# A change to a kernel

A Trainium2 kernel in raw Bass. Each change is traced through the code before it is run; then its result is given, and at the end why.

## The inputs

The reference program's inputs, by name, type and shape:

~~~text
L0_attn_x: float32 [2, 1024, 512]
L0_attn_Wq: float32 [512, 512]
L0_attn_bq: float32 [512]
L0_attn_Wk: float32 [128, 512]
L0_attn_bk: float32 [128]
L0_attn_Wv: float32 [128, 512]
L0_attn_bv: float32 [128]
L0_attn_Wo: float32 [512, 512]
L0_attn_bo: float32 [512]
L0_ffn_gate_w: float32 [1408, 512]
L0_ffn_up_w: float32 [1408, 512]
L0_ffn_down_w: float32 [512, 1408]
L0_ffn_gate_s: float32 [1408]
L0_ffn_up_s: float32 [1408]
L0_ffn_down_s: float32 [512]
~~~

## The kernel

This version passes the check below. Parts that the changes do not touch are left out, as marked.

~~~python
import itertools
from contextlib import ExitStack
import numpy as np
import concourse.bass as bass
import concourse.mybir as mybir
F32 = mybir.dt.float32
F32R = mybir.dt.float32r
BF16 = mybir.dt.bfloat16
ALU = mybir.AluOpType
ACT = mybir.ActivationFunctionType
AX = mybir.AxisListType
B, T, D = 2, 1024, 512
NKV, HD, F = 8, 16, 1408
KT = D // 128
# ... lines 15 to 21 stand in the diff
NC_ = 16 * len(KPART)
class Count:
    def __init__(self, sem):
        self.sem, self.v, self.after = sem, 0, {}
    def next(self, key=None, n=1):
        self.v += n
        self.after[key] = self.v
        return self.sem, n
    def at(self, key=None):
        return self.sem, self.after.get(key, 1)
class Once:
    def __init__(self, e):
        self.e, self.passed = e, {}
    def wait_ge(self, sem, value):
        if value > self.passed.get(sem, 0):
            self.passed[sem] = value
            self.e.wait_ge(sem, value)
# ... lines 39 to 47 left out
def post_ln_layer(nc, xT_d, x_d, wqk_d, wv_d, bqk_d, bv_d, wo_d, bo_d, wf_d, gs_d, us_d, ds_d,
# ... lines 49 to 54 left out
    with ExitStack() as ctx:
        def sb(name, shape, dt=F32):
            return ctx.enter_context(nc.sbuf_tensor(name, shape, dt))
        base_wo = 32 * ((nc.sbuf_base + 31) // 32)
        wo = sb("wo", [128, KT, 512])
        x1a = sb("x1a", [128, 8, 512])
        base_x = 32 * ((nc.sbuf_base + 31) // 32)
        x1b = sb("x1b", [128, 8, 512])
        ds = sb("ds", [128, 512])
        bv = sb("bv", [128, 128])
        bqk = sb("bqk", [128, 5])
        gs = sb("gs", [128, FI])
        us = sb("us", [128, FI])
        ident = sb("ident", [128, 128])
        half = sb("half", [128, 8])
# ... lines 70 to 76 stand in the diff
        rn = sb("rn", [128, 64])
        lowb = sb("lowb", [128, 1])
        ones = sb("ones", [128, 1])
        flag = sb("flag", [1, 8], mybir.dt.int32)
        base_a = nc.sbuf_base
        A = sb("A", [128, 17152])
        wqk = A[:, 0:2560].rearrange("p (m k c) -> p m k c", m=5, k=KT)
        wv = A[:, 2560:3072].rearrange("p (k c) -> p k c", k=KT)
        xT = A[:, 3072:7168].rearrange("p (h k t) -> p h k t", h=2, k=KT)
        cosT = A[:, 7168:8192]
        sinT = A[:, 8192:9216]
        qraw = [A[:, 9216 + 1024 * i:10240 + 1024 * i] for i in range(2)]
        qrots = [A[:, 11264 + 1024 * i:12288 + 1024 * i] for i in range(2)]
# ... lines 90 to 98 stand in the diff
        hi_r = [at(f"hi_r{i}", base_a - base + 4 * (11264 + 1024 * i), [128, 1024], F32R) for i in range(2)]
        lo_r = [at(f"lo_r{i}", base_a - base + 4 * (9216 + 1024 * i), [128, 1024], F32R) for i in range(2)]
        in_a = lambda c: base_a - base + 4 * c
        xl = at("xl", in_a(3072), [128, 2, KT, 512], F32R)
        xh = [at(f"xh{j}", in_a(13824 + 512 * j) if j < 6 else 86656 + 2048 * (j - 6), [128, 512], F32R)
              for j in range(8)]
        wl = [at(f"wl{m}", in_a(512 * m), [128, KT, 128], F32R) for m in range(5)]
        wh = [at(f"wh{m}", p, [128, KT, 128], F32R)
              for m, p in enumerate((84608, in_a(2048), in_a(0), in_a(512), 82560))]
        xh0 = [at(f"xh0{j}", 66176 + 2048 * j, [128, 512], F32R) for j in range(8)]
        xl0 = [at(f"xl0{j}", base_x - base + 2048 * j, [128, 512], F32R) for j in range(8)]
        wh0 = {m: at(f"wh0{m}", 82560 + 4096 * (m - 1), [128, KT, 128], F32R) for m in (1, 2, 3)}
        wl0 = {m: at(f"wl0{m}", 84608 + 4096 * (m - 1), [128, KT, 128], F32R) for m in (1, 2, 3)}
        ath = [at(f"ath{k}", in_a(3072 + 1024 * k), [128, 1024], F32R) for k in range(KT)]
        atl = [at(f"atl{k}", 66176 + 4096 * k, [128, 1024], F32R) for k in range(KT)]
        woh = at("woh", in_a(13824), [128, KT, 512], F32R)
        wol = at("wol", base_wo - base, [128, KT, 512], F32R)
        o = 0
        Qt, Kt = [], []
        for i in range(3):
# ... lines 119 to 126 stand in the diff
        o += 2208
        pvs = [Bn[:, o + 512 * i:o + 512 * i + 512] for i in range(2)]
        o += 1024
        AT = [Bn[:, o + 1024 * i:o + 1024 * i + 1024] for i in range(6)]
        o += 6144
        RB = Bn[:, o:o + 1024]
        o += 1024
        assert o == NB_
        PSA = ctx.enter_context(nc.psum_tensor("PSA", [128, 4, 512], F32))
        PS2 = ctx.enter_context(nc.psum_tensor("PS2", [128, 3, 512], F32))
        PV = ctx.enter_context(nc.psum_tensor("PV", [128, 512], F32))
        sg = [at("sg0", 8192, [128, 512])[:, :], at("sg1", 28672, [128, 512])[:, :]]
        hTx = [[at(f"hT{p}{i}", 2048 * (2 * i + j), [128, 512], F32R) for j, p in enumerate("hl")] for i in range(2)]
        x1Tx = [[at(f"x1T{p}{n}", o + 8192 * j, [128, KT, 512], F32R) for j, p in enumerate("hl")]
                for n, o in enumerate((12288, 32 * ((base_a + 8223) // 32) - base))]
        hTz = [[at(f"hz{p}{i}", (12288 + 4096 * i if i < 4 else in_a(12800 + 1024 * (i - 4))) + 2048 * j, [128, 512], F32R)
                for j, p in enumerate("hl")] for i in range(KEPT)]
# ... lines 144 to 149 left out
        woh1 = [at(f"woh1{k}", p, [128, 512], F32R)
                for k, p in enumerate((in_a(6160), in_a(6672), 90752, 92800))]
# ... lines 152 to 161 left out
        def bank(i):
            return PS2[:, i, :] if i < 3 else PV[:, :]
# ... lines 164 to 192 left out
        pe_score, pe_pv, pe_out = count("pe_score"), count("pe_pv"), count("pe_out")
        pe_flag, pe_turn, pe_gate, pe_down = count("pe_flag"), count("pe_turn"), count("pe_gate"), count("pe_down")
        act_ev, act_hi, act_pick = count("act_ev"), count("act_hi"), count("act_pick")
        act_split, act_exp, act_pv = count("act_split"), count("act_exp"), count("act_pv")
# ... lines 197 to 206 left out
        pool_low, pool_ve, pool_add = count("pool_low"), count("pool_ve"), count("pool_add")
        U = 16 * NG
        SPLIT = U - 12
        HELD = 4 * FI - KEPT
        stream = [(n, qt, g) for n in range(NG) for qh in range(2) for qt in range(4 * qh, 4 * qh + 4)
# ... lines 212 to 215 left out
                    (0, 6): (1, "rope"), (0, 10): (1, "h0"), (0, 12): (1, "h1"), (0, 13): (1, "out")}
        for at_u, j in project_at.items():
            u0 = 16 * at_u[0] + at_u[1] + 8
            rope_end.update({divmod(u0, 16): (j, "h0"), divmod(u0 + 2, 16): (j, "h1"), divmod(u0 + 3, 16): (j, "out")})
        values_at = (2, 10)
        out_at = {(10, 2): 0, (10, 10): 1, (11, 2): 2, (11, 10): 3}
        norm_at = {(10, 10): 0, (11, 2): 1, (11, 10): 2}
        recip_at = {(2, 13): 0, (4, 13): 1, (6, 5): 2, (8, 5): 3, (10, 5): 4, (12, 5): 5, (14, 5): 6}
        divide_at = {divmod(16 * n + v + 6, 16): kc for (n, v), kc in recip_at.items()}
        gather_at = {(n, {0: 13}.get(n, 5)): n + 2 for n in range(NG - 2)}
        x_at = {(part // 2, 8 * (part % 2)): (0, part) for part in range(4)}
        x_at.update({(2 + part // 2, 5 + 8 * (part % 2)): (1, part) for part in range(4)})
        ffn_at, low_at = {}, {}
        for i in range(FI):
            ffn_at.setdefault(divmod((181, 184, 189, 192, 204, 205, 207, 209, 221, 223, 228)[i], 16), []).append(i)
# ... lines 231 to 240 stand in the diff
            return hh >= 1
        def apart(hh):
            return 1 <= hh < 2 * NG - 1
        def low_max(hh):
            return (pool_ms if apart(hh) else dve_ms).at(("low", hh))
        def whole(hh):
            if joined(hh):
                return [dve_ms.at(("join", hh))]
# ... lines 249 to 270 stand in the diff
                order = [("turn", 0), ("turn", 1), 0, 1, *range(3, FI + 6), ("out", 0), ("out", 1), FI + 6,
                         ("out", 2), ("out", 3), *range(FI + 7, 4 * FI)]
            else:
                order = [("turn", 0), ("turn", 1)]
                for q in range(4 * FI):
                    tb, i = divmod(q, FI)
                    order += [q, *([("out", 2 * q - 6), ("out", 2 * q - 5)] if q in (3, 4) else ())]
                    order += [("turn", 2 * tb + 2 + (i == 6))] if i in (4, 6) and tb < 3 else []
            slots = {what: (513 + j) % 2 for j, what in enumerate(order)}
            if x:
                slots["turn", 1] = slots["turn", 0]
            return slots
        def stays(x):
            return HELD if x else 4 * FI - 2
        def gate_pairs(x, tb, i, j, k):
            if x:
                return [(wr[i][j][:, 128 * k:128 * k + 128], t[:, k, :]) for t in x1Tx[tb % 2]]
# ... lines 288 to 294 stand in the diff
        def steps_done(u):
            return min(2 * LEAD + 16 + 2 * (u + 1), len(stream))
        def tensor(e):
            w = Once(e)
            bank_free, slot_free = [None] * 6, [None] * 3
            first_half_free = [None] * 3
            def clear(point):
                if point:
                    w.wait_ge(*point)
            def product(ps, b, m, h, k, first, last, done=None):
                if b == 0 and m in (0, 4):
                    w.wait_ge(*landed[f"wq{m}"].at())
                    w.wait_ge(*landed[f"xT{h}{k}"].at())
                    pairs = [(wqk[:, m, k, :], xT[:, h, k, :])]
                elif b == 0:
# ... lines 310 to 317 left out
                for i, (v, t) in enumerate(pairs):
                    end = i == len(pairs) - 1
                    op = e.matmul(ps, v, t, start=first and i == 0, stop=last and end)
# ... lines 321 to 326 left out
            def pick(i, h, m0, ps, point):
                w.wait_ge(*point)
                w.wait_ge(*act_pick.at("sel"))
                c = slice(512 * h, 512 * h + 512)
# ... lines 331 to 333 left out
            def project_half(j, h, i, ks):
                b, m = jobs[j]
                clear(bank_free[i])
# ... lines 337 to 339 left out
                if ks[-1] == KT - 1:
                    bank_free[i] = act_ev.at((b, m, h))
            def value_rows(b, t, i, ks=range(KT)):
# ... lines 343 to 349 left out
                clear(bank_free[i])
                c = slice(128 * (t % 4), 128 * (t % 4) + 128)
                for k in ks:
                    op = e.matmul(bank(i)[:, c], xT[:, h, k, c], wv[:, k, :], start=(k == 0), stop=(k == KT - 1))
                if t % 4 == 3 and k == KT - 1:
                    op.then_inc(*pe_val.next((b, h)))
                    bank_free[i] = dve_val.at((b, h))
            def maxima_half(j):
                if j >= 2 * len(stream):
                    return
                k, h = divmod(j, 2)
                n, qt, g = stream[k]
                s = slot_of(k)
                clear(first_half_free[s] if h == 0 and first_half_free[s] else slot_free[s])
                if h == 0:
                    if n == 0:
                        for point in first_rows[qt // 4]:
                            w.wait_ge(*point)
                    else:
                        w.wait_ge(*rows_in[n % 3].at(n))
                p = 64 * (g // 2)
                op = e.matmul(slot_pair(s)[:, h, :], Qt[n % 3][p:p + NC_, g % 2, 128 * qt:128 * qt + 128],
                              Kt[n % 3][p:p + NC_, 512 * h:512 * h + 512], start=True, stop=True)
                if h == 0 and by_halves(k):
                    op.then_inc(*pe_max.next((k, 0)))
                if h == 1:
# ... lines 376 to 386 stand in the diff
                    for point in first_rows[qh]:
                        w.wait_ge(*point)
# ... lines 389 to 399 stand in the diff
                if kt == 0:
                    w.wait_ge(*dve_val.at((b, 1)))
                    if u == 0:
                        clear(bank_free[3])
# ... lines 404 to 415 stand in the diff
                    ps = banks[j]
                    clear(frees[j])
                    c = slice(128 * t, 128 * t + 128)
                    for k in range(KT):
                        if b == 0:
                            w.wait_ge(*pool_split.at(("at", k)))
                            w.wait_ge(*pool_split.at(("wo", k)))
                            pairs = [(ath[k][:, c], woh[:, k, :]), (atl[k][:, c], woh[:, k, :]),
                                     (ath[k][:, c], wol[:, k, :])]
                        elif x:
                            w.wait_ge(*dve_parts.at(("rows", k)))
                            w.wait_ge(*dve_parts.at(("out", k)))
                            pairs = [(ath1[k][:, c], woh1[k][:, :]), (atl1[k][:, c], woh1[k][:, :]),
                                     (ath1[k][:, c], wol[:, k, :])]
                        else:
# ... lines 431 to 433 left out
                        for i, (t_, v) in enumerate(pairs):
# ... lines 435 to 457 left out
            def gate_products(x, q, first, last):
# ... lines 459 to 471 left out
                for j, k, m in steps[first:last]:
                    if x and q == 2 and (k, m) == (0, 0):
                        w.wait_ge(*act_exp.at(4 * U - 3 + j))
# ... lines 475 to 477 left out
                if last >= len(steps):
# ... lines 479 to 481 left out
            def down_tile(x, q, t, done):
# ... lines 483 to 489 left out
                for m, (v, t_) in enumerate(pairs):
# ... lines 491 to 494 left out
            def down(x, q):
                tb, i = divmod(q, FI)
                if q == 0:
                    w.wait_ge(*act_exp.at(4 * U - 1))
# ... lines 499 to 501 left out
                for t in range(4):
                    if i == 0 and tb > 0:
                        w.wait_ge(*dve_z.at((x, "scale", tb - 1, t)))
                    down_tile(x, q, t, pe_down.next((x, q)) if t == 3 else None)
            def feed_forward(x):
                series = fill_series() if x else {}
                done = 0
                bank_free[4], bank_free[5] = first_half_free[0], slot_free[0]
                for u in range(SPLIT, U):
                    for g in crosswise:
                        scores(u, g)
                    if x and u in (SPLIT, SPLIT + 2):
                        turn_rows(x, 0, (u - SPLIT) // 2)
                    for _ in range(series.get(u, 0)):
                        gate_products(x, 0, done, done + 1)
                        done += 1
                    weigh(u - 1)
                slot_free[0], first_half_free[0] = bank_free[5], None
                if x:
                    gate_products(x, 1, 0, 4)
                weigh(U - 1)
# ... lines 523 to 544 left out
                rows = range(stays(x), 4 * FI)
                order = [(t, q) for t in range(2) for q in rows[:-1]] + [(t, 4 * FI - 1) for t in range(2)]
                for t, q in order + [(t, q) for t in (2, 3) for q in rows]:
                    down_tile(x, q, t, pe_down.next((x, "last", t)) if q == 4 * FI - 1 else None)
            w.wait_ge(*pool_one.at("first"))
            for _ in range(2):
                e.matmul(PV[:, :], Vflat[:, 0:128], Vflat[:, 0:512], start=True, stop=True)
# ... lines 552 to 568 left out
            bank_free[2] = dve_pick.at(("q", 0, 1))
            halves = itertools.count()
            def advance(times):
                for _ in range(times):
                    maxima_half(next(halves))
            def pick_last(a):
                clear(bank_free[3])
                pick(1, 1, 2 + 2 * a, bank(3), pool_cs.at("lo"))
                bank_free[3] = act_pick.at(("q", 1, a))
            for k in range(8 + LEAD):
                advance(4)
# ... lines 580 to 594 left out
                    j, h = ((0, 1), (1, 0), (1, 1))[(k - 6) // 2]
                    project_half(j, h, (2, 3)[h], (2 * (k % 2), 2 * (k % 2) + 1))
            bank_free[0] = bank_free[1] = dve_max[2].at(20)
            def background(u):
                at_u, pair = divmod(u, 16), free_banks(u)
                if at_u in project_at:
                    for h, i in enumerate(pair):
                        project_half(project_at[at_u], h, i, (0, 1, 2, 3))
                if at_u == values_at:
                    for t in range(8):
                        value_rows(1, t, pair[t // 4])
                if at_u in out_at:
                    t2 = out_at[at_u]
                    out_project(False, 0, t2, [bank(i) for i in pair], [bank_free[i] for i in pair])
                    for j, i in enumerate(pair):
# ... lines 610 to 624 stand in the diff
                    w.wait_ge(*dve_flag.at("flag"))
            v0 = [c.v for c in counts]
            start = dict(w.passed), list(bank_free), list(slot_free)
            low_bits = e.value_load(flag[0:1, 0:1])
            with e.If(low_bits < 1):
                feed_forward(True)
            for c, v in zip(counts, v0):
                c.v = v
            w.passed, bank_free[:], slot_free[:] = start
            with e.Else():
                feed_forward(False)
        def scalar(e):
            w = Once(e)
            def load(dst, src, name):
                e.dma_start(dst, src).then_inc(*landed[name].next(n=16))
# ... lines 640 to 662 left out
                    e.copy(xh0[j][:, :], xT[:, h, k, :]).then_inc(*act_split.next(("x0", h, k)))
            def evacuate_raw(j, h, i):
                b, m = jobs[j]
                w.wait_ge(*pe_proj.at((b, m, h)))
                w.wait_ge(*landed["bqk"].at())
                if j < 2:
                    w.wait_ge(*parts_out[j].at((0, (4, 0)[j])))
                    w.wait_ge(*pe_pick.at(((0, 1, 0), (1, 1, 4))[j]))
                else:
                    w.wait_ge(*parts_out[j % 2].at(jobs[j - 2]))
                e.activation(qraw[j % 2][:, 512 * h:512 * h + 512], bank(i), ACT.Identity, bias=bqk[:, m:m + 1]).then_inc(
                    *act_ev.next((b, m, h)))
            def round_half(j, h):
                c = slice(512 * h, 512 * h + 512)
                w.wait_ge(*pool_rope.at((j, "rope")))
# ... lines 678 to 689 stand in the diff
                    w.wait_ge(*pe_pv.at(u))
                    if h >= 2:
                        w.wait_ge(*num_out[h % 2].at(h - 2))
                    e.copy(pvs[h % 2], PV[:, :]).then_inc(*act_pv.next(h))
            def turn_rows(x, tb, pair):
                s = ffn_slots(x)["turn", 2 * tb + pair]
                w.wait_ge(*pe_turn.at((x, tb, pair)))
                w.wait_ge(*pe_score.at(64 * (NG - 1) - 1))
                free_of_attention()
                if tb >= 2:
                    w.wait_ge(*pe_gate.at((x, (tb - 1) * FI - 1)))
                for j in range(2):
                    c0 = 256 * pair + 128 * j
                    e.copy(x1Tf[tb % 2][:, :, c0:c0 + 128],
                           PSA[:, 2 * s + j, :].rearrange("p (k c) -> p k c", k=KT)).then_inc(
                        *act_x.next(("turn", tb, pair)))
            def free_of_attention():
                w.wait_ge(*pe_pv.at(U - 1))
                w.wait_ge(*num_out[0].at(2 * NG - 2))
                w.wait_ge(*num_out[1].at(2 * NG - 1))
            def gate(x, q):
# ... lines 711 to 713 left out
                w.wait_ge(*pe_score.at(64 * NG - 1))
                if q >= 2:
                    w.wait_ge(*(dve_h if x else dve_gate).at((x, q - 2)))
                e.activation(sg[q % 2], gate_bank(x, q, 0), ACT.Silu, scale=gs[:, i:i + 1]).then_inc(
# ... lines 718 to 734 left out
            def round_rows(k):
# ... lines 736 to 739 left out
                e.copy(ath1[k][:, :], AT[(4 + k) % 6]).then_inc(*act_parts.next(("rows", k)))
# ... lines 741 to 746 left out
            def feed_forward(x):
                for u in range(SPLIT, U):
                    for g in crosswise:
                        exponent(u, g)
                    finish(u - 1)
                finish(U - 1)
# ... lines 753 to 788 left out
            place(Kt[0][0:NC_, 0:512], PSA[0:NC_, 0, :], pe_pick.at((0, 0, 0)), ("k", 0))
            place(Kt[0][64:64 + NC_, 0:512], PSA[64:64 + NC_, 0, :], pe_pick.at((0, 0, 0)), ("k", 0))
            round_first(0, 1, dve_rope.at((0, 1)))
            evacuate_last()
            place(Qt[0][:, 0, 0:512], bank(0), pe_pick.at((1, 0, 2)), ("q", 0, 0))
            place(Kt[0][0:NC_, 512:1024], PSA[0:NC_, 1, :], pe_pick.at((0, 1, 0)), ("k", 1))
            swap_last()
            round_w(2)
            round_first(1, 1, pool_cs.at("rope"))
            round_w(3)
            evacuate_raw(0, 0, 2)
            for a in range(2):
                place(Qt[0][:, a, 512:1024], bank(3), pe_pick.at((1, 1, 2 + 2 * a)), ("q", 1, a))
            evacuate_raw(0, 1, 3)
            evacuate_raw(1, 0, 2)
            evacuate_raw(1, 1, 3)
            for u in range(SPLIT):
                at_u = divmod(u, 16)
                for g in range(4):
                    exponent(u, g)
# ... lines 809 to 816 stand in the diff
                    w.wait_ge(*dve_flag.at("flag"))
            v0, passed = [c.v for c in counts], dict(w.passed)
            low_bits = e.value_load(flag[0:1, 0:1])
            with e.If(low_bits < 1):
                feed_forward(True)
            for c, v in zip(counts, v0):
                c.v = v
            w.passed = passed
            with e.Else():
                feed_forward(False)
        def vector(e):
            w = Once(e)
            before_ln = []
            def turn_pairs(i, h):
                raw, qrot, cos, sin = cols_of(i, h)
# ... lines 832 to 844 left out
            def low_first(i, h):
                c = slice(512 * h, 512 * h + 512)
# ... lines 847 to 860 left out
            def maximum(k, halves=(0, 1)):
                if k >= len(stream):
                    return
                s, hh = slot_of(k), k // 16
                g, qt = stream[k][2], stream[k][1]
# ... lines 866 to 868 left out
                if by_halves(k):
                    for h in halves:
                        w.wait_ge(*pe_max.at((k, 0) if h == 0 else k))
                        col = nmx[:, hh % 2, c0 + 16 * (h == 0):c0 + 16 * (h == 0) + 1]
                        e.tensor_reduce(col, slot_pair(s)[:, h, :], AX.X, ALU.max, negate=True).then_inc(
                            *dve_max[s].next((k, 0) if h == 0 else k))
                else:
                    w.wait_ge(*pe_max.at(k))
                    e.tensor_reduce(nmx[:, hh % 2, c0:c0 + 1], slot_pair(s), AX.XY, ALU.max, negate=True).then_inc(
                        *dve_max[s].next(k))
                if 1 in halves and k % 16 == 15:
                    if joined(hh):
                        join_max(hh)
                    if not apart(hh):
                        split_max(hh)
                        turn_max(hh)
# ... lines 885 to 894 stand in the diff
                for point in whole(hh):
                    w.wait_ge(*point)
                if hh >= 1:
                    w.wait_ge(*dve_ms.at(("turn", hh - 1)))
                e.tensor_copy(msp[:, 0:16], top).then_inc(*dve_ms.next(("high", hh)))
                w.wait_ge(*dve_ms.at(("high", hh)))
                e.tensor_tensor(msp[:, 16:32], top, msp[:, 0:16].bitcast(F32), ALU.subtract).then_inc(
                    *dve_ms.next(("low", hh)))
            def turn_max(hh):
                w.wait_ge(*low_max(hh))
                if hh >= 2:
                    w.wait_ge(*max_out[hh % 2].at(hh - 2))
                e.transpose(mrow[:, hh % 2, :], msp[:, :].bitcast(F32)).then_inc(*dve_ms.next(("turn", hh)))
            def reciprocal(kc):
                w.wait_ge(*den_in.at(kc))
# ... lines 910 to 912 left out
            def measure_rows(src, points, key):
                for point in points + before_ln:
                    w.wait_ge(*point)
                for j, row in enumerate(src):
# ... lines 917 to 920 left out
            def scale_rows(rows, key, done, done_key):
                w.wait_ge(*pool_ve.at(("pow", key)))
                for j, row in enumerate(rows):
# ... lines 924 to 932 left out
            def add_rows(x, b, t2, banks):
                for j, row in enumerate(rows_of(b, t2)):
# ... lines 935 to 937 left out
            def turn_rows(tb, pair):
                s = ffn_slots(True)["turn", 2 * tb + pair]
                w.wait_ge(*pe_score.at(64 * (NG - 1) - 1))
# ... lines 941 to 967 left out
            def free_of_attention():
                w.wait_ge(*act_exp.at(4 * U - 1))
                w.wait_ge(*pe_pv.at(U - 1))
# ... lines 971 to 991 left out
            def low_rows(k):
                w.wait_ge(*act_parts.at(("rows", k)))
                e.tensor_tensor(atl1[k][:, :], AT[(4 + k) % 6], ath1[k][:, :].bitcast(F32), ALU.subtract).then_inc(
                    *dve_parts.next(("rows", k)))
# ... lines 996 to 999 left out
            def scale_down(x, tb):
# ... lines 1001 to 1006 left out
                for t in range(4):
                    if tb >= 1:
                        w.wait_ge(*out_out[t // 2].at((x, tb - 1)))
                    e.tensor_tensor(zz(x, t), bank(t), ds[:, :], ALU.mult).then_inc(*dve_z.next((x, "scale", tb, t)))
            def add_x1(x, tb):
                for t in range(4):
                    w.wait_ge(*dve_z.at((x, "scale", tb, t)))
# ... lines 1014 to 1016 left out
            def last_scale(x, t):
                w.wait_ge(*pe_down.at((x, "last", t)))
                w.wait_ge(*out_out[t // 2].at((x, 2)))
                e.tensor_tensor(zz(x, t), bank(t), ds[:, :], ALU.mult).then_inc(*dve_z.next((x, "scale", 3, t)))
                if t == 3:
                    w.wait_ge(*dve_z.at((x, "scale", 3, t)))
                    e.tensor_tensor(zz(x, t), zz(x, t), x1[1][:, 4 + t, :], ALU.add).then_inc(*dve_z.next((x, "last", t)))
            def last_measure(x, t):
                w.wait_ge(*(dve_z if t == 3 else pool_add).at((x, "last", t)))
# ... lines 1026 to 1035 left out
            def feed_forward(x):
                for u in range(SPLIT, U):
                    if x and u in (SPLIT, SPLIT + 2):
                        turn_rows(0, (u - SPLIT) // 2)
                    if u == U - 9:
                        first_norm(x, 0, 3)
                    if x and u in (U - 8, U - 7):
                        turn_blocks(0, u - U + 10, pair_of(wo, u - U + 8), landed["wo2"].at())
# ... lines 1044 to 1100 left out
            for i in range(3):
                for p in (32, 96):
                    e.memset(Kt[i][p:p + 18, :].bitcast(F32), 1.0).then_inc(*dve_const.next())
            e.memset(ones[:, :], 1.0).then_inc(*dve_const.next())
            e.memset(half[:, :], -0.5).then_inc(*dve_const.next())
# ... lines 1106 to 1111 left out
            place(Qt[0][:, 1, 0:512], bank(2), pe_pick.at((1, 0, 4)), ("q", 0, 1))
            place(Kt[0][64:64 + NC_, 512:1024], PSA[64:64 + NC_, 1, :], pe_pick.at((0, 1, 0)), ("k", 1))
# ... lines 1114 to 1119 left out
            for u in range(SPLIT):
# ... lines 1121 to 1125 left out
                if at_u == values_at:
                    for h, i in enumerate(free_banks(u)):
# ... lines 1128 to 1133 left out
                if at_u == (15, 0):
                    w.wait_ge(*pool_low.at((FI - 1, 2)))
# ... lines 1136 to 1151 left out
        def gpsimd(e):
# ... lines 1153 to 1163 left out
            def split_max(hh):
                top = nmx[:, hh % 2, 0:16]
# ... lines 1166 to 1168 left out
                e.tensor_copy(msp[:, 0:16], top).then_inc(*pool_ms.next(("high", hh)))
                w.wait_ge(*pool_ms.at(("high", hh)))
                e.tensor_tensor(msp[:, 16:32], top, msp[:, 0:16].bitcast(F32), ALU.subtract).then_inc(
# ... lines 1172 to 1192 left out
            def split_x(h, u):
                w.wait_ge(*landed[f"xTb{h}"].at())
                w.wait_ge(*pe_val.at((1, 1)))
                w.wait_ge(*pe_pv.at(u - 1))
                for k in range(KT):
                    split(xT[:, h, k, :], xh[4 * h + k][:, :], xl[:, h, k, :], ("x", h))
            def split_w(m, u):
# ... lines 1200 to 1203 left out
                w.wait_ge(*pe_pv.at(u - 1))
                split(wqk[:, m], wh[m][:, :, :], wl[m][:, :, :], ("w", m))
            def split_at(k, u):
                w.wait_ge(*pool_at.at(k))
                w.wait_ge(*pe_proj.at((1, 3, 1)))
                w.wait_ge(*pe_pv.at(u - 1))
                split(AT[k], ath[k][:, :], atl[k][:, :], ("at", k))
            def split_wo(k, u):
                w.wait_ge(*landed["wo"].at())
                w.wait_ge(*pe_proj.at((1, 3, 1)))
                w.wait_ge(*pe_pv.at(u - 1))
                split(wo[:, k, :], woh[:, k, :], wol[:, k, :], ("wo", k))
            def add_bo(b, u):
                w.wait_ge(*landed["bo"].at())
                w.wait_ge(*pe_pv.at(u - 1))
# ... lines 1219 to 1225 left out
            def add_low(i, u):
# ... lines 1227 to 1229 left out
                w.wait_ge(*pe_pv.at(u - 1))
                if i == 0:
                    w.wait_ge(*pe_out.at((False, 0, 7)))
                for j in range(3):
                    if (i, j) == (0, 0):
                        e.tensor_copy(lowsum, low[:, j, :, 0]).then_inc(*pool_low.next((i, j)))
                        continue
                    w.wait_ge(*pool_low.at((i, j - 1) if j else (i - 1, 2)))
                    e.tensor_copy(lowf, low[:, j, :, 0]).then_inc(*pool_low.next(("part", i, j)))
                    w.wait_ge(*pool_low.at(("part", i, j)))
                    e.tensor_tensor(lowsum, lowsum, lowf, ALU.add).then_inc(*pool_low.next((i, j)))
            def spread_of(n, key):
# ... lines 1242 to 1245 left out
                e.tensor_tensor(ve[:, 1, 0:n], ve[:, 0, 0:n], half[:, 0:n], ALU.pow).then_inc(*pool_ve.next(("pow", key)))
            def last_add(x, t):
                w.wait_ge(*dve_z.at((x, "scale", 3, t)))
                e.tensor_tensor(zz(x, t), zz(x, t), x1[1][:, 4 + t, :], ALU.add).then_inc(*pool_add.next((x, "last", t)))
            def last_spread(x, t):
# ... lines 1251 to 1257 left out
                e.tensor_tensor(ve[:, 1, t:t + 1], ve[:, 0, t:t + 1], half[:, 0:1], ALU.pow).then_inc(
# ... lines 1259 to 1299 left out
            for u in range(SPLIT):
# ... lines 1301 to 1331 left out
                for i in low_at.get(at_u, ()):
# ... lines 1333 to 1344 left out
        def sync(e):
# ... lines 1346 to 1351 left out
            def load_angles(h):
                c = slice(512 * h, 512 * h + 512)
# ... lines 1354 to 1368 left out
            def gather(n):
                b, kv = divmod(n, NKV)
                i = n % 3
                if n >= 3:
                    w.wait_ge(*pe_score.at(64 * (n - 2) - 1))
# ... lines 1374 to 1377 left out
                for p in (0, 64):
                    for j in range(3):
                        e.dma_start(Kt[i][p + 16 * j:p + 16 * j + 16, :].bitcast(F32), ks[KPART[j]]).then_inc(
                            *rows_in[i].next(n, 16))
                w.wait_ge(*parts_of(b, kv // 2))
                for p in (0, 64):
                    h = h0 + p // 32
                    for j in range(3):
                        e.dma_start(Qt[i][p + 16 * j:p + 16 * j + 16, :, :].bitcast(F32), qs[QPART[j], :, h:h + 2, :]).then_inc(
                            *rows_in[i].next(n, 16))
            def write_max(hh):
                n, qh = divmod(hh, 2)
# ... lines 1390 to 1395 left out
                for p in (0, 64):
                    e.dma_start(Qt[n % 3][p + NC_:p + NC_ + 2, :, 512 * qh:512 * qh + 512].bitcast(F32),
                                mscr[hh % 2, :, p // 32:p // 32 + 2]).then_inc(*max_in[n % 3].next(hh, 16))
            def finish(u):
                if u % 8 == 7:
                    h = u // 8
                    n, qh = divmod(h, 2)
                    b, kv = divmod(n, NKV)
                    rows = slice(128 * (kv % 2), 128 * (kv % 2) + 128)
                    w.wait_ge(*act_pv.at(h))
                    e.dma_start(vscr[b * 4 + kv // 2, rows, 512 * qh:512 * qh + 512], pvs[h % 2]).then_inc(
                        *num_out[h % 2].next(h, 16))
                    if kv % 2 == 1 and qh == 1 and n < NG - 1:
                        regroup(b * 4 + kv // 2)
# ... lines 1410 to 1427 left out
            def copy_weights(i, part, *points):
                w.wait_ge(*landed[f"wf{i}"].at())
                for point in points:
                    w.wait_ge(*point)
                for j in ((0, 1), (2,))[part]:
                    e.dma_start(wr[i][j][:, :].bitcast(F32), wf[:, i, j]).then_inc(*wr_in[i, part].next(n=16))
# ... lines 1434 to 1450 left out
            def feed_forward(x):
                for u in range(SPLIT, U):
                    finish(u - 1)
                    if x and u in (U - 8, U - 7):
                        write_blocks(0, u - U + 10, pair_of(wo, u - U + 8))
                finish(U - 1)
                if x:
                    free_p = [act_exp.at(4 * U - 1), pe_pv.at(U - 1)]
                    free_b = [*free_p, num_out[0].at(2 * NG - 2), num_out[1].at(2 * NG - 1)]
                    copy_weights(0, 1, pe_score.at(64 * NG - 1))
                    copy_weights(3, 1, *free_p)
                regroup(7)
                if x:
                    copy_weights(4, 0)
                write_reciprocal(7)
                if x:
                    copy_weights(4, 1)
                    copy_weights(5, 0)
                read_reciprocal(7)
                if x:
                    copy_weights(5, 1)
                    for i, part in ((6, 0), (6, 1), (7, 0)):
                        copy_weights(i, part, *free_b)
                    copy_weights(7, 1, *(wr_in[i, p].at() for i in (5, 6) for p in range(2)))
                    copy_weights(8, 0)
                    copy_weights(8, 1)
                    read_blocks(1, *(wr_in[i, p].at() for i in range(1, 5) for p in range(2)))
                    copy_weights(9, 0)
                    copy_weights(9, 1, wr_in[7, 0].at(), wr_in[7, 1].at())
                    copy_weights(10, 0)
                    copy_weights(10, 1, wr_in[8, 0].at(), wr_in[8, 1].at())
# ... lines 1482 to 1527 left out
            for u in range(SPLIT):
# ... lines 1529 to 1531 left out
                if u == SPLIT - 1:
                    write_max(2 * NG - 1)
                if u >= 1:
                    finish(u - 1)
# ... lines 1536 to 1548 left out
                if at_u in x_at:
                    b, part = x_at[at_u]
                    t = slice(2 * part, 2 * part + 2)
# ... lines 1552 to 1558 left out
                        load(xT[:, h], xT_d[1, h], f"xTb{h}")
                if at_u in gather_at:
                    gather(gather_at[at_u])
                for i in ffn_at.get(at_u, ()):
                    w.wait_ge(*pe_proj.at((1, 3, 1)))
                    if i >= 2:
                        w.wait_ge(*pe_out.at((False, 0, 7)))
                    if i >= 4:
                        w.wait_ge(*parts_out[0].at((1, 2)))
                        w.wait_ge(*parts_out[1].at((1, 3)))
                        w.wait_ge(*pool_xb.at((1, 7)))
                    load(wf[:, i], wf_d[:, i], f"wf{i}")
                if at_u == (15, 2):
                    w.wait_ge(*dve_flag.at("flag"))
            copy_weights(0, 0, pe_score.at(64 * (NG - 1) - 1))
            copy_weights(1, 0, pe_score.at(64 * (NG - 1) - 1), pe_pv.at(8 * 16 - 1))
# ... lines 1575 to 1581 stand in the diff
                feed_forward(True)
            for c, v in zip(counts, v0):
                c.v = v
            w.passed = passed
            with e.Else():
                feed_forward(False)
        for program in (sync, tensor, scalar, vector, gpsimd):
            program(Blank())
        for c in counts:
            c.v = 0
        block = ctx.enter_context(nc.Block())
        block.sync(sync)
        block.tensor(tensor)
        block.scalar(scalar)
        block.vector(vector)
        block.gpsimd(gpsimd)
# ... lines 1598 to 1607 left out
def kernel(**inputs):
# ... lines 1609 to 1615 left out
    rows = lambda v, n=128: np.ascontiguousarray(np.broadcast_to(v[None, :], (n, v.shape[0])))
# ... lines 1617 to 1622 left out
    arrays = {
# ... lines 1624 to 1628 left out
        "bv": rows(g["L0_attn_bv"]),
        "wo": g["L0_attn_Wo"].T.reshape(KT, 128, D).transpose(1, 0, 2),
        "bo": rows(g["L0_attn_bo"]),
# ... lines 1632 to 1635 left out
        "ds": rows(g["L0_ffn_down_s"]),
# ... lines 1637 to 1649 left out
~~~

## The check

Each version is built for the chip and then run in the instruction-level simulator with its race detector on. The run must end, and the outputs must be finite and agree with the reference within bounds. A version can fail by a data race, a semaphore race, a deadlock, NaN or inf, wrong values, a read of memory that it has not written, or a refusal by the build. The simulator fills memory that was never written with NaN and refuses most reads of bytes that still belong to an earlier tile. The race detector takes semaphore waits and drains, with what follows from them, as order. Queue order serves between TensorE's matmuls and transposes, except in the row-tile case below; on another engine it does not order a compute instruction's write after an earlier compute instruction's read, whatever the distance. It also counts as data races, when nothing orders them, two engines on one PSUM bank and 32-partition quadrant, reads included; two matmuls from different row tiles of one tiling mode into one bank and quadrant; and two Pool instructions in which different Q7 cores both read or both write the same 16 partitions, the cores being counted from each operand's start partition. A wait on an engine's compute instruction covers its earlier compute instructions. Most reads of SBUF or PSUM bytes last written under another tensor's name are refused, padding included.

## Change 1, to the kernel above

~~~diff
--- before.py
+++ after.py
@@ -15,7 +15,7 @@
 FI = F // 128
 NG = B * NKV
 LEAD = 4
-NP_ = 8
+NP_ = 9
 QPART = (0, 1, 0)
 KPART = (0, 0, 1)
 KEPT = 6
@@ -70,7 +70,7 @@
         st = sb("st", [128, 4, 6])
         mv = sb("mv", [128, 4, 2])
         ve = sb("ve", [128, 2, 4])
-        nmx = sb("nmx", [128, 2, 24])
+        nmx = sb("nmx", [128, 2, 32])
         msp = sb("msp", [128, 32], F32R)
         mrow = sb("mrow", [128, 2, 32])
         dn = sb("dn", [128, 64])
@@ -90,9 +90,10 @@
         bo = A[:, 13312:13824]
         sel_in = A[:, 13952:14720]
         wf = A[:, 0:16896].rearrange("p (i j c) -> p i j c", i=FI, j=3)
-        NB_ = 9216 + 512 * NP_ + 2208 + 1024 + 6144 + 1024
+        NB_ = 9216 + 512 * (NP_ - 1) + 2208 + 1024 + 6144 + 1024
         base = nc.sbuf_base
         Bn = sb("Bn", [128, NB_])
+        P8 = sb("P8", [128, 512])
         def at(name, off, shape, dt=F32):
             return nc.alloc_sbuf_tensor_at(name, shape, dt, offset=base + off)
         sel = at("sel", base_a - base + 4 * 14720, [128, 6, 128], F32R)
@@ -119,8 +120,8 @@
             Qt.append(at(f"Qt{i}", 4 * o, [128, 2, 1024], F32R))
             Kt.append(at(f"Kt{i}", 4 * o + 8192, [128, 1024], F32R))
             o += 3072
-        Pb = [Bn[:, o + 512 * i:o + 512 * i + 512] for i in range(NP_)]
-        o += 512 * NP_
+        Pb = [Bn[:, o + 512 * i:o + 512 * i + 512] for i in range(NP_ - 1)] + [P8[:, :]]
+        o += 512 * (NP_ - 1)
         Vflat = Bn[:, o:o + 2208]
         Vp = Bn[:, o:o + 2176].rearrange("p (b t v c) -> p b t v c", b=B, t=8, v=NKV)
         vo = o
@@ -231,10 +232,16 @@
             low_at.setdefault(divmod(180 + 8 * (1, 1, 2, 3, 4, 4, 5, 5, 6, 6, 7)[i], 16), []).append(i)
         before_flag = 508
         crosswise = (0, 2, 1, 3)
+        def p_index(c):
+            return c % NP_ if c < 4 * SPLIT else (c + 4) % (NP_ - 1)
+        p_user, p_before = {}, {}
+        for c in range(4 * U):
+            p_before[c] = p_user.get(p_index(c))
+            p_user[p_index(c)] = c
         def slot_of(k):
             return k % 3 if k <= 20 else (k + (k >= before_flag)) % 2
         def by_halves(k):
-            return k >= 24 and stream[k][2] < 2
+            return k >= 24
         def last_steps(hh):
             return sorted({slot_of(k): k for k in range(16 * hh, 16 * hh + 16)}.values())
         def joined(hh):
@@ -249,22 +256,17 @@
             return [dve_max[slot_of(k)].at(k) for k in last_steps(hh)]
         def slot_pair(s):
             return PSA[:, 2 * s:2 * s + 2, :] if s < 2 else PS2[:, 0:2, :]
-        def pieces(c):
-            return [slice(0, 128), slice(128, 512)] if c % 8 == 7 and c < 4 * SPLIT else [slice(0, 512)]
         score_bank = {}
         for c in range(4 * SPLIT):
-            for p in range(len(pieces(c))):
-                score_bank[c, p] = len(score_bank) % 3
+            score_bank[c] = len(score_bank) % 3
         oldest = len(score_bank)
         last_ring = [oldest % 3, (oldest + 1) % 3, (oldest + 2) % 3, 4, 5]
         for i, (u, g) in enumerate(itertools.product(range(SPLIT, U), crosswise)):
-            score_bank[4 * u + g, 0] = last_ring[i % 5]
+            score_bank[4 * u + g] = last_ring[i % 5]
         def score_tile(i):
             return PS2[:, i, :] if i < 3 else PSA[:, i - 4, :]
-        def piece(c, p):
-            return c if p == len(pieces(c)) - 1 else (c, p)
         def free_banks(u):
-            last = score_bank[4 * u + 1, 0]
+            last = score_bank[4 * u + 1]
             return (last + 1) % 3, last
         def ffn_slots(x):
             if x:
@@ -288,7 +290,7 @@
             return [(wf[:, i, j, 128 * k:128 * k + 128], x1Tf[tb % 2][:, k, :])]
         def gate_bank(x, q, j):
             if x and q == 2:
-                return PS2[:, score_bank[4 * U - 3 + j, 0], :]
+                return PS2[:, score_bank[4 * U - 3 + j], :]
             return PSA[:, 2 * ffn_slots(x)[q] + j, :]
         def fill_series():
             return {u: 2 for u in range(U - 8, U)}
@@ -376,11 +378,11 @@
                     op.then_inc(*pe_max.next(k))
                     slot_free[s] = dve_max[s].at(k)
                     first_half_free[s] = dve_max[s].at((k, 0)) if by_halves(k) else None
-            def scores(u, g, p=0):
+            def scores(u, g):
                 n, v = divmod(u, 16)
                 qh, kt = divmod(v, 8)
                 c = 4 * u + g
-                cols, i = pieces(c)[p], score_bank[c, p]
+                i = score_bank[c]
                 clear(bank_free[i])
                 w.wait_ge(*max_in[n % 3].at(2 * n + qh))
                 if n == 0:
@@ -389,11 +391,10 @@
                 else:
                     w.wait_ge(*rows_in[n % 3].at(n))
                 rows = slice(64 * (g // 2), 64 * (g // 2) + NC_ + 2)
-                e.matmul(score_tile(i)[:, cols], Kt[n % 3][rows, 128 * kt:128 * kt + 128],
-                         Qt[n % 3][rows, g % 2, 512 * qh + cols.start:512 * qh + cols.stop], start=True, stop=True).then_inc(
-                    *pe_score.next(piece(c, p)))
-                bank_free[i] = act_exp.at(piece(c, p))
-            def weigh(u):
+                e.matmul(score_tile(i), Kt[n % 3][rows, 128 * kt:128 * kt + 128],
+                         Qt[n % 3][rows, g % 2, 512 * qh:512 * qh + 512], start=True, stop=True).then_inc(*pe_score.next(c))
+                bank_free[i] = act_exp.at(c)
+            def weigh(u, half=None):
                 n, v = divmod(u, 16)
                 kt = v % 8
                 b, kv = divmod(n, NKV)
@@ -404,12 +405,14 @@
                     else:
                         w.wait_ge(*act_pv.at(u // 8 - 1))
                 o = vo + ((b * 8 + kt) * NKV + kv) * 17
+                cols = slice(0, 512) if half is None else slice(256 * half, 256 * half + 256)
                 for g in range(4):
                     c = 4 * u + g
                     w.wait_ge(*act_exp.at(c))
-                    op = e.matmul(PV[32 * g:32 * g + 32, :], Bn[:, o:o + 32], Pb[c % NP_],
-                                  start=(kt == 0), stop=(kt == 7), tile_position=(0, 32 * g))
-                op.then_inc(*pe_pv.next(u))
+                    op = e.matmul(PV[32 * g:32 * g + 32, cols], Bn[:, o:o + 32], Pb[p_index(c)][:, cols],
+                                  start=(kt == 0), stop=(kt == 7 and half != 0), tile_position=(0, 32 * g))
+                if half != 0:
+                    op.then_inc(*pe_pv.next(u))
             def out_project(x, b, t2, banks, frees):
                 for j in range(2):
                     t = 2 * t2 + j
@@ -610,15 +613,27 @@
                         bank_free[i] = dve_y.at((False, 0, 2 * t2 + j))
             for u in range(SPLIT):
                 at_u = divmod(u, 16)
-                for g in range(4):
-                    scores(u, g)
+                if u % 2 == 0:
+                    scores(u, 0)
+                    advance(3)
+                    scores(u, 1)
+                    background(u)
+                    scores(u, 2)
+                    if u >= 1:
+                        weigh(u - 1, 0)
                     advance(1)
-                    if len(pieces(4 * u + g)) == 2:
-                        scores(u, g, 1)
-                    if g == 1:
-                        background(u)
-                    if u >= 1 and g == (3, 2)[u % 2]:
-                        weigh(u - 1)
+                    scores(u, 3)
+                else:
+                    scores(u, 0)
+                    advance(1)
+                    if u >= 2:
+                        weigh(u - 2, 1)
+                    scores(u, 1)
+                    advance(2)
+                    scores(u, 2)
+                    advance(1)
+                    scores(u, 3)
+                    weigh(u - 1)
                 if at_u == (15, 1):
                     flag_sum()
                 if at_u == (15, 2):
@@ -678,12 +693,10 @@
                 e.copy(qrots[j % 2][:, c].bitcast(F32R), qraw[j % 2][:, c]).then_inc(*act_hi.next((j, h)))
             def exponent(u, g):
                 c = 4 * u + g
-                for p, cols in enumerate(pieces(c)):
-                    w.wait_ge(*pe_score.at(piece(c, p)))
-                    if c >= NP_:
-                        w.wait_ge(*pe_pv.at((c - NP_) // 4))
-                    e.activation(Pb[c % NP_][:, cols], score_tile(score_bank[c, p])[:, cols], ACT.Exp, scale=0.25).then_inc(
-                        *act_exp.next(piece(c, p)))
+                w.wait_ge(*pe_score.at(c))
+                if p_before[c] is not None:
+                    w.wait_ge(*pe_pv.at(p_before[c] // 4))
+                e.activation(Pb[p_index(c)], score_tile(score_bank[c]), ACT.Exp, scale=0.25).then_inc(*act_exp.next(c))
             def finish(u):
                 if u % 8 == 7:
                     h = u // 8
@@ -809,8 +822,8 @@
                     if g == 1 and at_u in project_at:
                         for h, i in enumerate(free_banks(u)):
                             evacuate_raw(project_at[at_u], h, i)
-                if u >= 1:
-                    finish(u - 1)
+                    if g == 0 and u >= 3 and u % 2:
+                        finish(u - 2)
                 if at_u in rope_end and rope_end[at_u][1] in ("h0", "h1"):
                     round_half(rope_end[at_u][0], int(rope_end[at_u][1] == "h1"))
                 if at_u == (15, 2):
@@ -885,10 +898,10 @@
                 if k % 16 == 0 and k > 16 and apart(hh - 1):
                     turn_max(hh - 1)
             def join_max(hh):
-                top, rest = nmx[:, hh % 2, 0:16], nmx[:, hh % 2, 16:24]
                 for k in last_steps(hh):
                     w.wait_ge(*dve_max[slot_of(k)].at(k))
-                top, rest = (v.rearrange("p (g t) -> p g t", t=4)[:, :, (2 if hh == 1 else 0):4] for v in (top[:, 0:8], rest))
+                top, rest = (nmx[:, hh % 2, c:c + 16].rearrange("p (g t) -> p g t", t=4)[:, :, (2 if hh == 1 else 0):4]
+                             for c in (0, 16))
                 e.tensor_tensor(top, top, rest, ALU.min).then_inc(*dve_ms.next(("join", hh)))
             def split_max(hh):
                 top = nmx[:, hh % 2, 0:16]
@@ -1575,7 +1588,7 @@
             copy_weights(1, 1)
             copy_weights(2, 0, pe_out.at((False, 0, 7)))
             copy_weights(2, 1, pool_low.at((FI - 1, 2)))
-            copy_weights(3, 0, pool_low.at((FI - 1, 2)))
+            copy_weights(3, 0, pool_low.at((FI - 1, 2)), pe_pv.at(p_user[NP_ - 1] // 4))
             v0, passed = [c.v for c in counts], dict(w.passed)
             low_bits = e.value_load(flag[0:1, 0:1])
             with e.If(low_bits < 1):
~~~

### Trace

1. Hunks in diff order.
- `NP_` becomes 9.
- `nmx` becomes 32 columns wide.
- `Bn` keeps its size and `P8` (2048 B) is allocated after it.
- `Pb` is the eight old blocks plus `P8`.
- New `p_index`, `p_user` and `p_before`; `by_halves` is true for every k >= 24.
- `pieces` is gone; `score_bank` is keyed by c.
- `gate_bank` uses the new key.
- `scores` writes one whole tile.
- `weigh` can take half the PV columns.
- The TensorE loop is reordered by parity of u.
- `exponent` waits on `p_before`.
- ACT `finish(u-2)` runs on odd u.
- `join_max` spans columns 16:32.
- `copy_weights(3, 0)` gains a `pe_pv` wait.

2. Space, in bytes.
- wo, x1a and x1b: 40960.
- ds 2048, bv 512, bqk/gs/us padded 160, ident 512: 44192.
- half, st, mv and ve 192; nmx 256; msp 128; mrow, dn and rn 768: 45536.
- lowb, ones and flag padded 96: 45632. A 68608: 114240.
- Bn = (9216+4096+2208+1024+6144+1024)·4 = 94848: 209088. P8 2048: 211136.

The Trainium skill's SBUF page gives about 208 KiB (212992), so 1856 remain before any starting base. It fits on the printed lines.

3. Does anything else own P8's bytes? `wl03` starts at 92800 and is 2048 long, so it ends at 94848, exactly where P8 starts. The new wait on `copy_weights(3, 0)` suggests that a `wr[3]` tile lies over P8; the `wr` addresses are left out. `p_index` gives 8 only for c < 976, and the last such c is 971, so the wait is `pe_pv.at(242)`. In the closing section `(c + 4) % 8` never gives 8, so neither branch reads P8 after that copy. `weigh(242)` is issued at u=243, inside the common loop, so sync can meet the wait. Closed for `wr[3]` parts 0 and 1.

4. P ring at the switch. Indices of c = 967..975 are 4,5,6,7,8,0,1,2,3. Then 976..979 take 4,5,6,7 (previous users 967..970), and 980..983 take 0..3 (users 972..975). `p_before` records exactly these. ACT's write waits `pe_pv.at(p_before[c] // 4)`, and for an odd user step that increment is on half 1, issued after half 0. Matmuls complete in program order per the skill's TensorE page, so both halves have read. The WAR hazard is closed. P8 is first written by exponent c=8 and first read by `weigh(2)`, after `act_exp.at(8)`.

5. Score banks. c%3 for c<976; 975 is in bank 0 and 976 in bank 1. The ring is [1,2,0,4,5]: banks 1, 2 and 0 are reused oldest first, each behind `clear(bank_free[i])`. Banks 4 and 5 take `first_half_free[0]` and `slot_free[0]`. Step 511 has slot (511+1)%2=0 and is by halves, so `first_half_free[0]` is a real point and covers its half-0 reader. For q == 2: c=1021 is ring position 46%5=1, bank 2; c=1022 is position 45%5=0, bank 1. Both are below 3, as `PS2[:, ...]` requires, and each is guarded by `act_exp.at(4 * U - 3 + j)`. The release of these banks before `down` is partly left out.

6. Does a half-column `weigh` break accumulation? Start clears a whole bank × quadrant, says the skill's PSUM page. Halves are used only for odd steps, so kt is 1, 3, 5 or 7 and `start=(kt == 0)` is false. The step with kt=0 is even and whole, so it clears once and sets all 512 columns. Order for steps 7 and 8: `weigh(7,0)` at u=8; `weigh(7,1)` then `weigh(8)` at u=9. Group 8 starts after group 7 ends and after `act_pv.at(u // 8 - 1)`. Values are right. Of the two halves, the stop flag is set only on half 1; the skill says it has no effect on hardware, and how the builder treats it is not shown.

7. Coverage of `weigh`. u=0: none. u=1: `weigh(0)`. u=2: (1,0). u=3: (1,1) and 2. u=243: (241,1) and 242. Then `feed_forward` at u=244 issues `weigh(243)` whole, and so on. Each step is done once. `advance` sums to 3+1 on even u and 1+2+1 on odd u, still four halves.

8. Is there a cycle between PE and ACT? Exponent (u,0) needs pe_pv(u-3); (u,1..3) need pe_pv(u-2).
- Odd u: `scores(u,0)` needs act_exp(u-1,1), which needs pe_pv(u-3), issued whole at u-2. `weigh(u-2,1)` follows. `scores(u,3)` needs act_exp(u,0), free. `weigh(u-1)` needs exponents of u-1, all free.
- Even u: `scores(u,0)` needs exp(u-1,1), hence pe_pv(u-3), issued at u-1 after its `scores(.,0)`. `weigh(u-1,0)` needs exp(u-1,3), also pe_pv(u-3). No cycle.

9. ACT `finish(u-2)` on odd u. For step 7 it runs at u=9 after exponent (9,0). PE issues `weigh(7,1)` after `scores(9,0)` and one half maximum, neither needing later ACT work. `weigh(8)` waits for act_pv(0), and the scores before it need only up to exp(9,0), which precedes finish. Step 239 is finished at u=241, 247 in `feed_forward`. Sync's `finish(u-1)` stalls one step longer at u=8; maxima of a half are complete four steps before its scores, and gathers at v=5 or 13 run well ahead. It closes on timing of the printed schedules, although the exact `write_max` line is left out.

10. `background(u)` runs only on even u. Are odd entries lost? `values_at` is (2,10), and `out_at` uses v=2 and 10. The literal of `project_at` is left out, so that part is undetermined. Banks: `free_banks` gives the bank of c=4u+1 and that of c=4u-1, both cleared through act_exp, and ACT evacuates after g == 1, matching the PE position after `scores(u,1)`. Three halves now precede it. The third is h=0 of step 2u+25, needing the reduce of step 2u+23, issued by DVE for the previous u. No cycle on DVE.

11. Pool pacing. A Pool wait on pe_pv(u-1) with even u now resolves at PE step u+1, after `scores(u+1,0)` and one half. Worst case is DVE in `turn_max(2)` after step 48 at u=12, waiting for Pool. PE needs only `dve_max` (48,0) for step 50 half 0, already issued before `turn_max`. `weigh(11,1)` then proceeds. ACT's `round_half` at the end of even u also lies after every exponent that `weigh(u-1,1)` requires. Closed.

12. `nmx`. Half 0 writes c0+16, at most 31, inside 32. For hh == 1, steps 16..23 are whole and steps 24..31 by halves; these are qt 6 and 7 for all g, matching `[:, :, 2:4]`. For later hh, all 16 columns are joined. The old layout fits c0 = 4g + t. Both inputs are SBUF, same start partition, equal shape, and `ALU.min` suits negated maxima. `join_max` waits on the last step per slot. The reuse guard for `nmx` is in left-out lines; columns 16:24 already needed the same guard.

13. Weighing. No printed line gives a fault. The riskiest new access is ACT's write into the nine-slot ring while TensorE reads half tiles; it is closed by `w.wait_ge(*pe_pv.at(p_before[c] // 4))` with the increment on half 1. Remaining doubt lies in the unseen `project_at` parity, the `wr` addresses and the order of DVE and Pool loops. The forecast is a pass.

Verdict before the run: it passes the check (chance of passing: 77 in 100).

### Result

The version passed the check.

## Why change 1 passed

A near version failed with a data race:

~~~text
RaceCondition: Single-core race (core 0)
WRITE(wr3_1_143) without proper synchronization with prior op READ(P8) which is PE instruction #3895, but this WRITE is only synchronized with PE instructions through #3834. The current op is SDMA packets on HWDGE queue of SP (qSPDynamicHW) engines 0,1,2,3,4,5,6,7,8,9,10,11,12,13,14,15 (#426 on engine 0).
Prior Instruction I-7025 :  PE Matmult out=[dt.float32@PV_set+16384:[[512, 32], [1, 512]]] in=[dt.float32@P8_set:[[512, 128], [1, 512]], dt.float32@Bn_set+15471:[[23712, 128], [1, 32]]] start_tensor_calc=False stop_tensor_calc=True tile_size=(128, 32) tile_position=(0, 32) 
[cut]
~~~

From that version to this one:

~~~diff
--- before.py
+++ after.py
@@ -233,4 +233,10 @@
         before_flag = 508
         crosswise = (0, 2, 1, 3)
+        def p_index(c):
+            return c % NP_ if c < 4 * SPLIT else (c + 4) % (NP_ - 1)
+        p_user, p_before = {}, {}
+        for c in range(4 * U):
+            p_before[c] = p_user.get(p_index(c))
+            p_user[p_index(c)] = c
         def slot_of(k):
             return k % 3 if k <= 20 else (k + (k >= before_flag)) % 2
@@ -404,5 +410,5 @@
                     c = 4 * u + g
                     w.wait_ge(*act_exp.at(c))
-                    op = e.matmul(PV[32 * g:32 * g + 32, cols], Bn[:, o:o + 32], Pb[c % NP_][:, cols],
+                    op = e.matmul(PV[32 * g:32 * g + 32, cols], Bn[:, o:o + 32], Pb[p_index(c)][:, cols],
                                   start=(kt == 0), stop=(kt == 7 and half != 0), tile_position=(0, 32 * g))
                 if half != 0:
@@ -689,7 +695,7 @@
                 c = 4 * u + g
                 w.wait_ge(*pe_score.at(c))
-                if c >= NP_:
-                    w.wait_ge(*pe_pv.at((c - NP_) // 4))
-                e.activation(Pb[c % NP_], score_tile(score_bank[c]), ACT.Exp, scale=0.25).then_inc(*act_exp.next(c))
+                if p_before[c] is not None:
+                    w.wait_ge(*pe_pv.at(p_before[c] // 4))
+                e.activation(Pb[p_index(c)], score_tile(score_bank[c]), ACT.Exp, scale=0.25).then_inc(*act_exp.next(c))
             def finish(u):
                 if u % 8 == 7:
@@ -1583,5 +1589,5 @@
             copy_weights(2, 0, pe_out.at((False, 0, 7)))
             copy_weights(2, 1, pool_low.at((FI - 1, 2)))
-            copy_weights(3, 0, pool_low.at((FI - 1, 2)))
+            copy_weights(3, 0, pool_low.at((FI - 1, 2)), pe_pv.at(p_user[NP_ - 1] // 4))
             v0, passed = [c.v for c in counts], dict(w.passed)
             low_bits = e.value_load(flag[0:1, 0:1])
~~~

The easiest place to break is `P8`. The near version's message shows that `wr3_1` overlays it; the address of `wr` is left out.

There the ring was `Pb[c % NP_]` to the end, so c = 980, 989, 998, 1007 and 1016 fell on `P8` after SPLIT. The named read has `tile_position=(0, 32)` and `Bn_set+15471`: 15471 - 13312 = 2159 = 127·17, so b = 1, kt = 7, kv = 7, which with 989 % 9 = 8 is `weigh(247)`, g = 1, in `feed_forward`. Sync issued `copy_weights(3, 0, pool_low.at((FI - 1, 2)))` before its branch. With that wait and the ones before it, the write was ordered after PE only through #3834, and the read is #3895.

Here `(c + 4) % (NP_ - 1)` keeps every c from 976 on blocks 0 to 7. The last `P8` user is c = 971, step 242, and the copy now waits `pe_pv.at(p_user[NP_ - 1] // 4)`. `weigh(242)` is issued in the common loop at u = 243, so the wait is reachable. `p_before` gives ACT the right previous reader where the ring shrinks from nine to eight.

The rule is the checker's: a DMA write needs a wait that covers another engine's earlier compute read of the same bytes. The message applies it. Either half of the repair alone is not run.

On a chip. No chip run of this version is shown, and a pass in the simulator leaves that open.

The trace in hindsight. The forecast was right. Step 3 decided it, from the hint of the new wait; step 4 checked the ring at the switch.

Step 4 is false in one clause: "for an odd user step that increment is on half 1". Step 243, the user c = 972 to 975 that it has just listed, is weighed whole in `feed_forward`; its increment still follows all its reads.

Steps 3 (`wr` addresses), 5 (bank release), 9 (`write_max`), 10 (`project_at`), 11 (DVE and Pool loops) and 12 (the layout of c0, the `nmx` guard) rested partly on left-out lines. The pass settles these doubts, and the space in step 2, for the simulator and the build.

To carry over. When a buffer is added to a ring over bytes that a later DMA reuses, compute the last user of that slot through the final section. Check that the DMA waits for that reader, and that each ring write waits for the true previous user where the ring length changes.
